# A change to a kernel

A Trainium2 kernel in raw Bass. Each change is traced through the code before it is run; then its result is given, and at the end why.

## The inputs

From the reference program:

~~~python
kernel_name = 'mk_prb_d1_jaxref_r8_17d34e'
~~~

The reference program's inputs, by name, type and shape:

~~~text
L0_attn_hidden_states: float32 [1, 1024, 256]
L0_attn_Wq: float32 [256, 256]
L0_attn_Wk: float32 [256, 256]
L0_attn_Wv: float32 [256, 256]
L0_attn_Wo: float32 [256, 256]
L0_attn_splat_positions: float32 [16, 8, 16]
L0_attn_splat_directions: float32 [16, 8, 16]
L0_attn_splat_log_scales: float32 [16, 8]
L0_attn_splat_log_amplitudes: float32 [16, 8]
L0_attn_directional_strength: float32 []
L0_attn_position_sensitivity: float32 []
L0_attn_gsa_strength: float32 []
L0_ffn_input_ids: int32 [4, 128]
L0_ffn_gate_w: float32 [16, 256]
L0_ffn_gate_b: float32 [16]
L0_ffn_W1: float32 [16, 176, 256]
L0_ffn_W3: float32 [16, 176, 256]
L0_ffn_W2: float32 [16, 256, 176]
L0_ffn_Ws1: float32 [176, 256]
L0_ffn_Ws3: float32 [176, 256]
L0_ffn_Ws2: float32 [256, 176]
~~~

## The kernel

This version passes the check below. Parts that the changes do not touch are left out, as marked.

~~~python
from contextlib import ExitStack
import concourse.bass as bass
from concourse import mybir
def bass_splat_attention_moe_layer(nc, x, wqkvo, positions, directions, log_scales, log_amplitudes,
                                   strength, sensitivity, gsa_gate, gate_w, gate_b,
                                   w13, w2, ws13, ws2, out):
    f32, bf16, u32 = mybir.dt.float32, mybir.dt.bfloat16, mybir.dt.uint32
    ALU, ACT, AX = mybir.AluOpType, mybir.ActivationFunctionType, mybir.AxisListType
    T, D = x.shape
    P = 128
    NT = T // P
    KD = D // P
    H, NS, HD = 16, 8, 16
    E, I, CAP = 16, 176, 128
    I2 = I // 2
    CH = 512
    NC = T // CH
    TC = CH // P
    GH = 2
    NG = H // GH
    GW = GH * HD
    SPL = 3
    WB, XB, YB = 3, 2, 2
    QB = 3
    RUNS = [(0, 0, 3), (48, 1, 2), (80, 2, 1)]
    KR = HD * 6
    KS = KR + 2
    NEG = -1.0e30
    DUMP = E * CAP
    EPS = 1e-5
    SAFE = 40.0
    SCALE = HD ** -0.5
    xn_d = nc.dram_tensor("xn_scratch", (T, D), f32).ap()
    ids_d = nc.dram_tensor("ids_scratch", (DUMP + 2 * T, 1), u32).ap()
    ye_d = nc.dram_tensor("ye_scratch", (E * CAP, D), f32).ap()
    gap_d = nc.dram_tensor("gap_scratch", (NG, 2, GH, T), bf16).ap()
    ctx = ExitStack()
    with ctx:
        def sb(name, shape, dt):
            return ctx.enter_context(nc.sbuf_tensor(name, shape, dt))
        def sem(name):
            return ctx.enter_context(nc.semaphore(name))
        acc = sb("acc", [P, NT, D], f32)
        xx = sb("xx", [P, 2, NT * D], f32)
        xn = xx[:, 0, :].rearrange("p (n d) -> p n d", d=D)
        xnT = xx[:, 1, :].rearrange("p (k t) -> p k t", k=KD)
        gath = xx[:, :, :].rearrange("p k (n d) -> p k n d", d=D)
        wt = sb("wt", [P, 4, KD, D], f32)
        xe = wt[:, 0, :, :]
        ye = wt[:, 1, :, :]
        xeT = wt[:, 2, 0, :].rearrange("p (k c) -> p k c", k=KD)
        v_full = sb("v_full", [P, NT, H, 2 * HD], f32)
        stage = [sb(f"stage{n}", [KS, QB if n < 2 else 2, GH, T], bf16) for n in range(4)]
        qs, ks, fq, fk = stage
        arena_p = sb("arena_p", [P, 6, 1024], f32)
        arena_o = sb("arena_o", [P, 4, T], f32)
        rest_ = sb("rest", [P, 2, T], f32)
        split = sb("split", [P, 4, SPL, 2, T], bf16)
        sq = [split[:, 2 + s, :, :, :].rearrange("p b c t -> p (b c t)").bitcast(f32)[:, 0:KD * T]
              .rearrange("p (m t) -> p m t", m=KD) for s in range(2)]
        qk_half = [arena_p[:, 0:2, :], xx[:, 0, :].rearrange("p (s t) -> p s t", s=2)]
        feat = arena_o[:, :, :].rearrange("p (s m) t -> p s m t", s=2)
# ... lines 63 to 83 left out
        ident_b = sb("ident_b", [P, P], bf16)
        mask_t = sb("mask_t", [P, P], bf16)
        mask_n = sb("mask_n", [P, P], bf16)
        upper = sb("upper", [P, P], bf16)
        ones_b = sb("ones_b", [P, P], bf16)
# ... lines 89 to 120 left out
        ps = ctx.enter_context(nc.psum_tensor("ps", [P, 8, CH], f32))
        psb = ps[:, :, :].rearrange("p b n -> p (b n)").bitcast(bf16).rearrange("p (b n) -> p b n", b=8)
        par_in, wqk_in, wvo_in, gate_in, ws_in = (sem(n) for n in ("par_in", "wqk_in", "wvo_in", "gate_in", "ws_in"))
        consts, ones_set, ones_in = sem("consts"), sem("ones_set"), sem("ones_in")
# ... lines 125 to 127 left out
        xn_ready, par_exp, gw_ready, gate_dve, gate_act = (sem(n) for n in ("xn_ready", "par_exp", "gw_ready", "gate_dve", "gate_act"))
        ohs_ready, slots_ready, v_done = sem("ohs_ready"), sem("slots_ready"), sem("v_done")
        first_part, squares, features = sem("first_part"), sem("squares"), sem("features")
        part_done = [sem(f"part_done{n}") for n in range(8)]
        pro_full = sem("pro_full")
        xn_out, ids0_out, ids_out, ids_in = sem("xn_out"), sem("ids0_out"), sem("ids_out"), sem("ids_in")
        qk_in = [sem(f"qk_in{n}") for n in range(QB)]
        f_in = [sem(f"f_in{n}") for n in range(2)]
        aux_full, aux_free = sem("aux_full"), sem("aux_free")
        std_ready, std_exp, gsa_ready, gsa_exp = sem("std_ready"), sem("std_exp"), sem("gsa_ready"), sem("gsa_exp")
        acc_full, acc_free = sem("acc_full"), sem("acc_free")
        o_ready = sem("o_ready")
        shift_in = [sem(f"shift_in{n}") for n in range(NC)]
        mhl_ready = sem("mhl_ready")
        xe_in = [sem(f"xe_in{n}") for n in range(XB)]
        w_in = [sem(f"w_in{n}") for n in range(WB)]
        th_ready = sem("th_ready")
        ye_out = [sem(f"ye_out{n}") for n in range(YB)]
        gath_in = [sem(f"gath_in{n}") for n in range(NT)]
# ... lines 147 to 155 left out
        PRO = [("xnT", (k, tq)) for tq in range(NC) for k in range(KD)]
# ... lines 157 to 159 left out
        EMPTIES = {"xnT": "act", "par": "dve", "gate": "dve", "proj": "act", "feat": "act", "v": "v"}
        PB = 5
        pro_act, pro_dve = sem("pro_act"), sem("pro_dve")
        emptied = []
        for n, (kind, _) in enumerate(PRO):
            who = EMPTIES[kind]
            emptied.append(({"act": pro_act, "dve": pro_dve, "v": v_done}[who], 1 + sum(EMPTIES[k] == who for k, _ in PRO[:n])))
        N_ACT = sum(EMPTIES[k] == "act" for k, _ in PRO)
        N_DVE = sum(EMPTIES[k] == "dve" for k, _ in PRO)
        def emptied_at(task):
            return emptied[PRO.index(task)][1]
        SPLIT_ORDER = [(0, 0), (1, 0), (0, 1), (1, 1), (2, 0), (2, 1), (3, 0), (3, 1)]
        POOL_THIRDS = (6, 7, 2, 3)
        def factor(n, m):
            return C1 if (n, m) == (2, 0) else 1.0
        def rest_buf(at):
            return rest_[:, at % 2, :] if at < 4 else arena_p[:, at - 2, :]
        def half_of(n, m):
            return qk_half[m][:, n, :] if n < 2 else feat[:, n - 2, m, :]
        PAIRS = [(ic, 2 * p) for ic in range(NC) for p in range((ic + 1) * TC // 2)]
        NP = len(PAIRS)
        NU = 2 * NP
        NSLOT = 4 * NP
        max0 = [("max2", (h,)) for h in range(GH)] + [("max", (h, it, 0)) for h in range(GH) for it in range(2, TC)]
        max1 = [("max", (h, it, pc)) for h in range(GH) for it in range(TC, NT) for pc in range(2)]
        def spread(tasks, first, last):
            return [(first + (last + 1 - first) * n // len(tasks), t) for n, t in enumerate(tasks)]
        def slotted(*lists):
            slots = [[] for _ in range(NSLOT)]
            for entries in lists:
                for at, t in entries:
                    slots[at].append(t)
            return slots
        ROUTE = 8
        SG = 4
        G0, G1 = 2, 6
        EG = E // (G1 - G0)
        def spread_late(tasks, first, last):
            late = [n for n in range(first, last + 1) if n % 4]
            return [(late[len(late) * n // len(tasks)], t) for n, t in enumerate(tasks)]
        maxima = spread_late(max0, 0, 6) + [(9, ("shift", 0))] + spread_late(max1, 7, 20) + [(22, ("shift", 1))]
        LATER = 8
        first_rest = [(n // 2, ("pre", t)) for n, t in enumerate(max1[LATER:])] + [(4, ("pre", ("shift", 1)))]
        first_maxima = spread_late(max0, 5, 9) + [(12, ("shift", 0))] + spread_late(max1, 10, 20) + [(22, ("shift", 1))]
        def chain(tasks, at):
            return [(n + 12 * (f // 2), (k, at + f)) for f in range(4) for k, n in tasks[f % 2]]
        SHARED = ((("sgu", 2), ("shT", 5), ("sy", 6)), (("sgu", 7), ("shT", 9), ("sy", 10)))
        EXPERT = ((("xT", 0), ("gu", 2), ("hT", 5), ("y", 6)), (("xT", 5), ("gu", 7), ("hT", 9), ("y", 10)))
        PLAN = []
# ... lines 209 to 231 left out
        END = [("oT", 1), ("rows", (1, 1)), ("out", (TC, 1)), ("out", (TC + 2, 1))]
        PRE0 = max0 + [("shift", 0)]
        PRE1 = max1[0:LATER]
        AB = 3
        UNBANKED = ("add", "route")
        CUM = 4
# ... lines 238 to 244 left out
        assert len(order_of) == len(sequence)
        def place(g, task):
            n = order_of[g, task]
            return 5 + n % AB, n + 1
        def group_of(kind, e):
            return e // SG if kind in ("sgu", "shT", "sy") else G0 + e // EG
        def count_of(kind, e):
            return place(group_of(kind, e), (kind, e))[1]
        def shape_of(ic, jb):
            off = max(0, jb * P - ic * CH)
            return off, jb // TC == ic
        N_QK, N_F = 12, 19
        def load_qk_row(eng, g, b, j, done):
            n, h = j // 6, j % 6 // 3
            row, part, num = RUNS[j % 3]
            head = g * GH + h
            m, p0 = head * HD // P, head * HD % P
            src = split[p0:p0 + HD, 0, part:part + 1, m, :].to_broadcast((HD, num, T)) if n == 0 else split[p0:p0 + HD, 1, 0:num, m, :]
            eng.dma_start(stage[n][row:row + num * HD, b, h, :], src).then_inc(done, 16)
        def load_feature_row(eng, g, b, j, done):
            if j < 12:
                h, w = j // 6, j % 2
                row, part, num = RUNS[j % 6 // 2]
                p0 = (g * GH + h) * NS
                eng.dma_start(fq[row + w:row + num * HD:2, b, h, :],
                              split[p0:p0 + NS, 2, part:part + 1, w, :].to_broadcast((NS, num, T))).then_inc(done, 16)
            elif j < 18:
                h = (j - 12) // 3
                row, part, num = RUNS[j % 3]
                p0 = (g * GH + h) * NS
                eng.dma_start(fk[row:row + num * HD, b, h, :],
                              split[p0:p0 + NS, 3, 0:num, :, :].rearrange("p s w t -> p (s w t)")).then_inc(done, 16)
            else:
                eng.dma_start(fq[KR:KS, b, :, :], gap_d[g:g + 1, :, :, :].rearrange("o s h t -> (o s) h t")).then_inc(done, 16)
        @block.gpsimd
        def _(pool):
            steps = [0]
            def link(ins):
                steps[0] += 1
                ins.then_inc(pool_step, 1)
                pool.wait_ge(pool_step, steps[0])
            def select(t, op, fill, base, pattern, mult):
                return nc.gpsimd.affine_select(out=t, in_=t, compare_op=op, fill=fill, base=base,
                                               pattern=pattern, channel_multiplier=mult)
# ... lines 289 to 292 left out
            link(nc.gpsimd.memset(zero_i[:, :], 0))
            for half in range(2):
                rows = blockm[64 * half:64 * half + 64, :, :]
                link(select(rows, ALU.is_ge, 0.0, 0, [[-NS, 8], [0, HD]], 1))
                ins = select(rows, ALU.is_ge, 0.0, NS - 1, [[NS, 8], [0, HD]], -1)
                ins.then_inc(block_ready, 1)
                pool.wait_ge(block_ready, half + 1)
            nc.gpsimd.memset(ones_b[:, :], 1.0).then_inc(ones_set, 1)
            pool.wait_ge(ones_set, 1)
            nc.gpsimd.memset(fq[KR:KS, 0, :, :], 0.0).then_inc(ones_set, 1)
            pool.wait_ge(ones_set, 2)
            nc.gpsimd.memset(ident_b[:, :], 0.0)
            nc.gpsimd.memset(mask_t[:, :], 0.0)
            nc.gpsimd.memset(mask_n[:, :], 0.0)
            link(nc.gpsimd.memset(upper[:, :], 1.0))
            select(ident_b[:, :], ALU.not_equal, 1.0, 0, [[-1, P]], 1)
            select(mask_t[:, :], ALU.is_ge, NEG, 0, [[1, P]], -1)
            select(mask_n[:, :], ALU.is_ge, NEG, 0, [[-1, P]], 1)
            link(select(upper[:, :], ALU.is_gt, 0.0, 0, [[1, P]], -1))
            pool.dma_start(ids_d[0:DUMP, :].rearrange("(e c) o -> e (c o)", c=CAP), zero_i[:, :]).then_inc(ids0_out, 16)
            def third_of(at):
                n, m = SPLIT_ORDER[at]
                pool.wait_ge(second_rest, at + 1)
                pool.wait_ge(second_part, at + 1)
                nc.gpsimd.tensor_tensor(split[:, n, 2, m, :], rest_buf(at), split[:, n, 1, m, :],
                                        ALU.subtract).then_inc(part_done[at], 1)
            pool.wait_ge(xn_ready, NT)
            nc.gpsimd.memset(v_full[:, :, :, HD:], 1.0)
# ... lines 321 to 324 left out
            link(nc.gpsimd.iota(iota_s[:, :, :], [[0, NT], [CAP, E]], base=0, channel_multiplier=0,
                                allow_small_or_imprecise_dtypes=True))
            nc.gpsimd.tensor_copy(dump[:, :, :], iota_i[:, :, :]).then_inc(consts, 1)
            for at in POOL_THIRDS:
                if at == POOL_THIRDS[2]:
                    pool.wait_ge(late_thirds, 1)
                third_of(at)
            def gather(e):
                nc.gpsimd.indirect_dma_start(
                    out=xe[:, e % XB, :], out_offset=None, in_=xn_d[:, :],
                    in_offset=bass.IndirectOffsetOnAxis(ap=ids_sb[:, e:e + 1], axis=0)).then_inc(xe_in[e % XB], 16)
# ... lines 336 to 346 left out
            pool.wait_ge(xn_out, 16)
            pool.wait_ge(pro_full, len(PRO))
            for e in range(XB):
                gather(e)
            for e in range(XB, E):
                pool.wait_ge(aux_full, count_of("xT", e - XB))
                gather(e)
            for b in range(YB):
                pool.wait_ge(ye_out[b], 16 * (E // YB))
            pool.wait_ge(aux_full, count_of("sgu", NT - 1))
            for at in (2, 3):
                pool.wait_ge(part_done[at], 1)
            for n in range(NT):
                for k in range(2):
# ... lines 361 to 364 left out
        def _(sp):
            w_v = wqkvo.rearrange("w (k p) d -> p w k d", p=P)
            for n in range(NC):
                sp.dma_start(acc[:, n * TC:(n + 1) * TC, :],
                             x[n * CH:(n + 1) * CH, :].rearrange("(n p) d -> p n d", p=P)).then_inc(x_in[n], 16)
            for w in range(2):
                sp.dma_start(wt[:, w, :, :], w_v[:, w, :, :]).then_inc(wqk_in, 16)
            for w in range(2, 4):
                sp.dma_start(wt[:, w, :, :], w_v[:, w, :, :]).then_inc(wvo_in, 16)
            sp.wait_ge(ones_set, 2)
            for t in (ks, fk):
                sp.dma_start(t[KR:KS, :, :, :].rearrange("p r h t -> p (r h t)"), ones_b[0:t.shape[1] * 32, :]).then_inc(ones_in, 16)
            sp.dma_start(gap_d.rearrange("g s h t -> s g (h t)"),
                         fq[KR:KS, 0:1, :, :].rearrange("s o h t -> s o (h t)").to_broadcast((2, NG, GH * T))).then_inc(zeros_out, 16)
            sp.wait_ge(xn_ready, NT)
            sp.dma_start(xn_d.rearrange("(n p) d -> p n d", p=P), xn).then_inc(xn_out, 16)
            def shift_rows(g, ic, to):
                sp.wait_ge(aux_free, place(g, ("shift", ic))[1])
                for h in range(GH):
                    sp.dma_start(qs[KR:KS, to % QB, h, ic * CH:(ic + 1) * CH],
                                 mT[h * 2 * TC:(h + 1) * 2 * TC, ic, :]).then_inc(shift_in[ic], 16)
            for j in range(N_QK):
                if j % 6 == 0:
                    sp.wait_ge(part_done[j // 6], 1)
                load_qk_row(sp, 0, 0, j, qk_in[0])
            for j in range(N_QK):
                load_qk_row(sp, 1, 1, j, qk_in[1])
            sp.dma_start(w13_sb[:, WB - 1, :, :], ws13.rearrange("(k p) i -> p k i", p=P)).then_inc(ws_in, 16)
            sp.wait_ge(wide_ready, 1)
            sp.wait_ge(zeros_out, 16)
            sp.wait_ge(ones_in, 32)
            needed = sp.value_load(wide[0:1, 0:1], min_val=0, max_val=1)
            with sp.If(needed > 0):
                for at in range(8):
                    sp.wait_ge(part_done[at], 1)
                for g in range(NG):
                    sp.wait_ge(own_turned, g + 1)
                    sp.nop(nofuse=True)
                    for j in range(N_QK):
                        load_qk_row(sp, g, QB - 1, j, own_in)
# ... lines 405 to 413 left out
            for at in range(4, 6):
                sp.wait_ge(part_done[at], 1)
            for j in range(12):
                load_feature_row(sp, 0, 0, j, f_in[0])
            shift_rows(-1, 0, 0)
            for at in range(6, 8):
                sp.wait_ge(part_done[at], 1)
            for j in range(12, N_F - 1):
                load_feature_row(sp, 0, 0, j, f_in[0])
            sp.dma_start(w2_sb[:, WB - 1, :, :], ws2.rearrange("(k p) d -> p k d", p=I2)).then_inc(ws_in, 16)
            def expert_in(e):
                sp.dma_start(w13_sb[:, e % WB, :, :], w13[e, :, :].rearrange("(k p) i -> p k i", p=P)).then_inc(w_in[e % WB], 16)
                sp.dma_start(w2_sb[:, e % WB, :, :], w2[e, :, :].rearrange("(k p) d -> p k d", p=I2)).then_inc(w_in[e % WB], 16)
            for g in range(NG):
                for at, tasks in enumerate(PLAN[g]):
                    for kind, a in tasks:
# ... lines 430 to 433 left out
                        elif kind == "y":
                            sp.wait_ge(aux_free, count_of("y", a))
                            sp.dma_start(ye_d[a * CAP:(a + 1) * CAP, :], ye[:, a % YB, :]).then_inc(ye_out[a % YB], 16)
                            if a + WB < E:
# ... lines 438 to 441 left out
                                expert_in(e)
                        elif (kind, a) == ("sy", NT - 1):
                            sp.wait_ge(aux_free, count_of("sy", NT - 1))
                            expert_in(WB - 1)
                    if g and at == 0:
                        sp.wait_ge(gsa_ready, g * NU)
                    if g + 1 < NG:
                        for j in range(2 * at, min(2 * at + 2, N_F)):
                            load_feature_row(sp, g + 1, (g + 1) % 2, j, f_in[(g + 1) % 2])
                    if g + 2 < NG and 0 <= at - 10 < N_QK:
                        if at == 10 and g == 1:
                            for late in (2, 3):
                                sp.wait_ge(part_done[late], 1)
                        load_qk_row(sp, g + 2, (g + 2) % QB, at - 10, qk_in[(g + 2) % QB])
            for g, n in ((NG - 1, 0), (NG - 1, 2), (NG, TC), (NG, TC + 2)):
                sp.wait_ge(aux_free, place(g, ("out", (n, 2 if n < TC else 1)))[1])
                sp.dma_start(out[n * P:(n + 2) * P, :].rearrange("(n p) d -> p n d", p=P), acc[:, n:n + 2, :]).then_inc(y_out, 16)
            sp.wait_ge(y_out, 16 * 4)
        @block.scalar
        def _(act):
            A = nc.scalar.activation
            for dst, src in ((pos[:, :], positions), (dire[:, :], directions), (LS, log_scales), (LA, log_amplitudes)):
                act.dma_start(dst, src).then_inc(par_in, 16)
            for dst, src in ((PS, sensitivity), (DS, strength), (GG, gsa_gate)):
                act.dma_start(dst, src.to_broadcast((P, 1))).then_inc(par_in, 16)
            act.dma_start(gw_sb[:, :, :], gate_w.rearrange("(k p) e -> p k e", p=P)).then_inc(gate_in, 16)
            act.dma_start(gb_sb[:, 0, :], gate_b.to_broadcast((P, E))).then_inc(gate_in, 16)
            act.wait_ge(var_ready, 1)
            A(vstd[:, 1, :], vstd[:, 0, :], ACT.Sqrt).then_inc(var_root, 1)
            def evacuate(task):
# ... lines 472 to 475 left out
                if kind == "xnT":
                    k, tq = a
                    A(xnT[:, k, tq * CH:(tq + 1) * CH], b, ACT.Copy).then_inc(pro_act, 1)
                elif kind == "proj":
                    s, m, tc = a
                    if a == (0, 1, 0):
                        act.wait_ge(xn_out, 16)
                    A(sq[s][:, m, tc * CH:(tc + 1) * CH], b, ACT.Square).then_inc(squares, 1)
                    A(qk_half[m][:, s, tc * CH:(tc + 1) * CH], b, ACT.Copy).then_inc(pro_act, 1)
                elif kind == "feat":
                    s, tc, w = a
                    A(feat[:, s, w, tc * CH:(tc + 1) * CH], b, ACT.Exp if w == 0 else ACT.Tanh,
                      bias=BG if w == 0 else BD).then_inc(pro_act, 1)
                else:
                    A(v_full[:, 2 * a:2 * a + 2, :, 0:HD].rearrange("p n h d -> p (n h) d"),
                      b.rearrange("p (n d) -> p n d", d=HD), ACT.Copy).then_inc(v_done, 1)
            def part0(at):
                n, m = SPLIT_ORDER[at]
                if n < 2:
                    act.wait_ge(pro_act, emptied_at(("proj", (n, m, 1))))
                elif m == 0:
                    act.wait_ge(pro_act, emptied_at(("feat", (n - 2, 1, 0))))
                else:
                    act.wait_ge(features, n - 1)
                A(split[:, n, 0, m, :], half_of(n, m), ACT.Copy, scale=factor(n, m)).then_inc(first_part, 1)
            def part1(at):
                n, m = SPLIT_ORDER[at]
                act.wait_ge(second_rest, at + 1)
                A(split[:, n, 1, m, :], rest_buf(at), ACT.Copy).then_inc(second_part, 1)
            for tq in range(NC):
                for k in range(KD):
# ... lines 507 to 551 left out
            for at in range(4, 8):
                act.wait_ge(part_done[at], 1)
            for g in range(NG):
                for p, (ic, jb) in enumerate(PAIRS):
                    for turn in range(4):
# ... lines 557 to 560 left out
                        to = probs0[:, p % 2, s, :, off:CH] if var == 0 else probs1[:, s, :, off:CH]
                        A(to, ps[:, 1 + 2 * s:3 + 2 * s, off:CH], ACT.Exp, scale=SCALE).then_inc(done, 1)
                        for kind, a in PLAN[g][4 * p + turn]:
                            if kind in ("gu", "sgu"):
                                bank, count = place(g, (kind, a))
                                act.wait_ge(aux_full, count)
                                A(th, ps[:, bank, 0:I], ACT.Tanh, scale=0.5).then_inc(th_ready, 1)
        @block.tensor
        def _(pe):
            M = nc.tensor.matmul
            pe.wait_ge(ident_ready, 1)
            def prologue(n):
# ... lines 573 to 612 left out
                        else:
                            last = M(b[half, :], gT[:, 2, half], qk_half[m][:, s, cols], start=True, stop=True)
                else:
                    pe.wait_ge(wvo_in, 32)
                    for i in range(2):
                        for k in range(KD):
                            last = M(b[:, i * D:(i + 1) * D], xnT[:, k, (2 * a + i) * P:(2 * a + i + 1) * P],
                                     wt[:, 2, k, :], start=k == 0, stop=k == KD - 1)
                last.then_inc(pro_full, 1)
            def aux(g, t, pr):
                kind, a = t
                if kind == "add" or (kind == "route" and a != CUM):
                    return
                bank, count = place(g, t)
                b = ps[:, bank, :]
                if count > AB:
                    pe.wait_ge(aux_free, count - AB)
                if kind == "max2":
                    for it in range(2):
                        n0, n1 = it * P, it * 2 * P + P
                        M(b[:, n0:n1], qs[0:KR, pr, a[0], it * P:(it + 1) * P], ks[0:KR, pr, a[0], 0:(it + 1) * P],
                          start=True, stop=False)
                        ins = M(b[:, n1 - P:n1], ident_b[:, :], mask_n[:, :], start=False, stop=True)
                elif kind == "max":
                    h, it, pc = a
                    n0, n1 = pc * CH, min((it + 1) * P, (pc + 1) * CH)
                    diag = n1 == (it + 1) * P
                    lhs = qs[0:KR, pr, h, it * P:(it + 1) * P]
                    ins = M(b[:, 0:n1 - n0], lhs, ks[0:KR, pr, h, n0:n1], start=True, stop=not diag)
                    if diag:
                        ins = M(b[:, n1 - n0 - P:n1 - n0], ident_b[:, :], mask_n[:, :], start=False, stop=True)
                elif kind == "shift":
                    pe.wait_ge(mhl_ready, (g + 1) * NC + (a + 1))
                    ins = nc.tensor.transpose(psb[0:2 * GH * TC, bank, 0:P],
                                              mhl[:, a, :, :, :].rearrange("p h s c -> p (h s c)"), ident_b[:, :])
                elif kind == "route":
                    pe.wait_ge(ohs_ready, 1)
                    M(b[:, 0:NT * E], upper[:, :], ohs[:, :, :].rearrange("p n e -> p (n e)"), start=True, stop=False)
                    for tl in range(NT - 1):
                        left = NT - 1 - tl
                        ins = M(b[:, (tl + 1) * E:NT * E].rearrange("p (n e) -> p n e", e=E), ones_b[:, :],
# ... lines 654 to 658 left out
                elif kind in ("gu", "sgu"):
                    if kind == "gu":
                        pe.wait_ge(aux_free, count_of("xT", a))
                        pe.wait_ge(w_in[a % WB], (a // WB + 1) * 32)
                    else:
# ... lines 664 to 668 left out
                elif kind in ("hT", "shT"):
                    pe.wait_ge(aux_free, count_of(kind.replace("hT", "gu"), a))
                    for c in range(2):
                        ins = nc.tensor.transpose(b[0:I2, c * P:(c + 1) * P], hh[:, c * I2:(c + 1) * I2], ident[:, :])
                elif kind in ("y", "sy"):
                    pe.wait_ge(aux_free, count_of(kind.replace("y", "hT"), a))
                    wb = a % WB if kind == "y" else WB - 1
                    for c in range(2):
# ... lines 677 to 681 left out
                elif kind == "rows":
                    k, tq = a
                    pe.wait_ge(o_ready, NG // 2 * NC if k == 0 else (NG - 1) * NC + tq + 1)
                    for i in range(TC):
                        ins = nc.tensor.transpose(b[:, i * P:(i + 1) * P], o_nat[:, tq * TC + i, k * P:(k + 1) * P], ident[:, :])
                else:
# ... lines 688 to 690 left out
                    for kk in halves:
                        at = NG // 2 if kk == 0 else NG - 1 if tq == 0 else NG
                        pe.wait_ge(aux_free, place(at, ("rows", (kk, tq)))[1])
                    for i in range(2):
                        for kk in halves:
                            ins = M(b[:, i * D:(i + 1) * D], oT[:, kk, (n + i) * P:(n + i + 1) * P], wt[:, 3, kk, :],
                                    start=kk == halves[0], stop=kk == halves[-1])
                ins.then_inc(aux_full, 1)
            def std(g, p, s):
                ic, jb = PAIRS[p]
                pr = g % QB
                off, diag = shape_of(ic, jb + s)
                if s == 0 and jb == 0:
                    pe.wait_ge(shift_in[ic], (g + 1) * 32)
                before = g * NU + (2 * (p - 1) + s + 1)
                if before > 0:
                    pe.wait_ge(gsa_exp, before)
                for h in range(GH):
                    b = ps[:, 1 + 2 * s + h, :]
                    ins = M(b[:, off:CH], ks[:, pr, h, (jb + s) * P:(jb + s + 1) * P],
                            qs[:, pr, h, ic * CH + off:(ic + 1) * CH], start=True, stop=not diag)
                    if diag:
                        ins = M(b[:, off:off + P], ident_b[:, :], mask_t[:, :], start=False, stop=True)
                ins.then_inc(std_ready, 1)
            def splat(g, p, s):
                ic, jb = PAIRS[p]
                pr = g % 2
                off, _ = shape_of(ic, jb + s)
                pe.wait_ge(std_exp, g * NU + (2 * p + s + 1))
                for h in range(GH):
                    ins = M(ps[:, 1 + 2 * s + h, off:CH], fk[:, pr, h, (jb + s) * P:(jb + s + 1) * P],
                            fq[:, pr, h, ic * CH + off:(ic + 1) * CH], start=False, stop=True,
                            skip_group_check=True)
                ins.then_inc(gsa_ready, 1)
            def pv(g, p):
                ic, jb = PAIRS[p]
                if jb == 0 and g * NC + ic > 0:
                    pe.wait_ge(acc_free, g * NC + ic)
                for s in range(2):
                    off, _ = shape_of(ic, jb + s)
# ... lines 731 to 738 left out
                if end:
                    ins.then_inc(acc_full, 1)
            n_v = PRO.index(("v", 0))
            for n in range(n_v):
                prologue(n)
            pe.wait_ge(wide_ready, 1)
            pe.wait_ge(pro_act, N_ACT)
            pe.wait_ge(consts, 1)
            needed = pe.value_load(wide[0:1, 0:1], min_val=0, max_val=1)
            with pe.If(needed > 0):
                pe.wait_ge(pro_dve, N_DVE)
                with pe.Fori(0, NG) as g:
                    pe.wait_ge(own_in, (g + 1) * (16 * (N_QK + N_F - 1)))
                    for n in range(GH * NT):
                        h, it = divmod(n, NT)
                        cols = [(pc, pc * CH, min((it + 1) * P, (pc + 1) * CH)) for pc in range(it // TC + 1)]
                        pe.wait_ge(own_read, g * (GH * NT) + (n + 1))
                        for pc, n0, n1 in cols:
                            diag = n1 == (it + 1) * P
                            ins = M(ps[:, 1 + pc, 0:n1 - n0], qs[0:KR, QB - 1, h, it * P:(it + 1) * P], ks[0:KR, QB - 1, h, n0:n1],
                                    start=True, stop=not diag)
                            if diag:
                                ins = M(ps[:, 1 + pc, n1 - n0 - P:n1 - n0], ident_b[:, :], mask_n[:, :], start=False, stop=True)
                        ins.then_inc(own_plain, 1)
                        pe.wait_ge(own_plain_read, g * (GH * NT) + (n + 1))
                        for pc, n0, n1 in cols:
                            ins = M(ps[:, 1 + pc, 0:n1 - n0], fq[0:KR, 1, h, it * P:(it + 1) * P], fk[0:KR, 1, h, n0:n1],
                                    start=False, stop=True, skip_group_check=True)
                        ins.then_inc(own_full, 1)
                    pe.wait_ge(own_split, g + 1)
                    nc.tensor.transpose(psb[0:2 * GH * NT, 3, 0:P], own_hl[:, :, :, :].rearrange("p s h n -> p (s h n)"),
                                        ident_b[:, :]).then_inc(own_turned, 1)
                    pe.wait_ge(own_rows, g + 1)
            pe.wait_ge(qk_in[0], 16 * N_QK)
            for t in max0:
                aux(-1, t, 0)
            prologue(n_v)
            prologue(n_v + 1)
            aux(-1, ("shift", 0), 0)
            prologue(n_v + 2)
            prologue(n_v + 3)
            for t in PRE1:
                aux(-1, t, 0)
            pe.wait_ge(pro_dve, N_DVE)
            pe.wait_ge(v_done, NT // 2)
            pe.wait_ge(ones_in, 32)
            std(0, 0, 0)
            std(0, 0, 1)
            for g in range(NG):
                pr = g % 2
                for p in range(NP):
                    def slot(n):
                        for t in PLAN[g][4 * p + n]:
                            if t[0] == "pre":
                                aux(-1, t[1], 0)
                                continue
                            if t[0] in ("max", "max2"):
                                pe.wait_ge(qk_in[(g + 1) % QB], ((g + 1) // QB + 1) * (16 * N_QK))
                            aux(g, t, (g + 1) % QB)
                    if p:
# ... lines 799 to 802 left out
                    if p == 0:
                        pe.wait_ge(f_in[pr], (g // 2 + 1) * (16 * N_F))
                    splat(g, p, 0)
                    slot(1)
                    splat(g, p, 1)
                    slot(2)
                    for s in range(2):
                        if p + 1 < NP:
                            std(g, p + 1, s)
                        elif g + 1 < NG:
                            if s == 0:
                                pe.wait_ge(qk_in[(g + 1) % QB], ((g + 1) // QB + 1) * (16 * N_QK))
                            std(g + 1, 0, s)
                        if s == 0:
# ... lines 817 to 821 left out
        def _(dve):
            V = nc.vector
            steps = [0]
            def link(ins):
                steps[0] += 1
                ins.then_inc(dve_step, 1)
                dve.wait_ge(dve_step, steps[0])
            def tt(out, a, b, op):
                return V.tensor_tensor(out, a, b, op)
            def rest_of(at):
                n, m = SPLIT_ORDER[at]
                dve.wait_ge(first_part, at + 1)
                if 2 <= at < 4:
                    dve.wait_ge(part_done[at - 2], 1)
                V.scalar_tensor_tensor(out=rest_buf(at), in0=half_of(n, m), scalar=factor(n, m),
                                       in1=split[:, n, 0, m, :], op0=ALU.mult, op1=ALU.subtract).then_inc(second_rest, 1)
            def third_of(at):
                n, m = SPLIT_ORDER[at]
                dve.wait_ge(second_rest, at + 1)
                dve.wait_ge(second_part, at + 1)
                tt(split[:, n, 2, m, :], rest_buf(at), split[:, n, 1, m, :], ALU.subtract).then_inc(part_done[at], 1)
            for t in range(NT):
                dve.wait_ge(x_in[t // TC], 16)
# ... lines 845 to 892 left out
            G = [g[:, :, :] for g in g_]
            R = [r_[:, n, :] for n in range(16)]
            def row(r):
                return r.unsqueeze(2).to_broadcast((P, NT, E))
            n = PRO.index(("par", 0))
            dve.wait_ge(pro_full, n + 1)
            V.reduce_sum(bound[:, 0:H], ps[0:1, n % PB, 3 * P:4 * P].rearrange("p (h n) -> p h n", n=NS), AX.X)
            V.tensor_copy(gT, ps[:, n % PB, 0:3 * P].rearrange("p (w c) -> p w c", w=3)).then_inc(pro_dve, 1)
            dve.wait_ge(pro_dve, 1)
            link(V.reduce_max(bound[:, H:H + 1], bound[:, 0:H], AX.X))
            V.tensor_scalar(wide[:, :], bound[:, H:H + 1], SAFE / SCALE, None, ALU.is_gt).then_inc(wide_ready, 1)
            def gate():
                dve.wait_ge(pro_dve, 2)
                V.scalar_tensor_tensor(out=G[1], in0=G[0], scalar=-1.0, in1=G[0], op0=ALU.mult, op1=ALU.max).then_inc(gate_dve, 1)
                V.tensor_scalar(G[5], G[0], 0.0, None, ALU.max)
            def plus_one():
                dve.wait_ge(gate_act, 1)
                V.tensor_scalar(G[3], G[2], 1.0, None, ALU.add).then_inc(gate_dve, 1)
                dve.wait_ge(gate_dve, 2)
                link(V.tensor_scalar(G[6], G[3], -1.0, None, ALU.add))
                link(V.tensor_scalar(G[7], G[6], 0.0, None, ALU.is_equal))
                link(tt(G[6], G[6], G[7], ALU.add))
                V.reciprocal(G[8], G[6])
                link(tt(G[9], G[7], G[2], ALU.mult))
                link(tt(G[8], G[8], G[2], ALU.mult))
            def softplus():
                dve.wait_ge(gate_act, 2)
                link(tt(G[8], G[8], G[4], ALU.mult))
                link(tt(G[8], G[8], G[9], ALU.add))
                tt(G[11], G[8], G[5], ALU.add).then_inc(gate_dve, 1)
            choose, score, oh = G[11], G[10], [G[2], G[5]]
            def top(k):
                link(V.reduce_max(R[0], choose, AX.X))
                link(tt(G[1], choose, row(R[0]), ALU.is_ge))
                link(tt(G[1], G[1], iota_r[:, :, :], ALU.mult))
                link(V.reduce_max(R[1], G[1], AX.X))
                link(tt(oh[k], G[1], row(R[1]), ALU.is_equal))
            def taken(k):
                link(tt(G[1], oh[k], score, ALU.mult))
                link(V.reduce_sum(R[2 + k], G[1], AX.X))
# ... lines 933 to 1037 left out
            def evac(of, ic):
                dve.wait_ge(acc_full, of * NC + ic + 1)
                V.tensor_copy(pv_sb[:, :], ps[:, 0, :]).then_inc(acc_free, 1)
            def product(s):
                dve.wait_ge(pro_act, emptied_at(("feat", (s, 1, 1))))
                gs, dr = feat[:, s, 0, :], feat[:, s, 1, :]
                if s == 0:
                    V.scalar_tensor_tensor(out=dr, in0=gs, scalar=C2, in1=dr, op0=ALU.mult, op1=ALU.mult).then_inc(features, 1)
                else:
                    tt(dr, gs, dr, ALU.mult).then_inc(features, 1)
# ... lines 1048 to 1111 left out
_INS = ["x", "wqkvo", "positions", "directions", "log_scales", "log_amplitudes", "strength", "sensitivity",
        "gsa_gate", "gate_w", "gate_b", "w13", "w2", "ws13", "ws2"]
def kernel(**inputs):
# ... lines 1115 to 1118 left out
    def a(name):
        return np.asarray(inputs[name])
    def c(v):
        return np.ascontiguousarray(v)
# ... lines 1123 to 1144 left out
    for name in _INS:
        v = c(laid[name])
        arrays[f"in_{name}_dram"] = v
        args.append(nc.dram_tensor(f"in_{name}_dram", v.shape, mb.dt.from_np(v.dtype), kind="ExternalInput").ap())
    out = nc.dram_tensor("out_dram", (x.shape[1], x.shape[2]), mb.dt.from_np(x.dtype), kind="ExternalOutput").ap()
# ... lines 1150 to 1153 left out
~~~

## The check

Each version is built for the chip and then run in the instruction-level simulator with its race detector on. The run must end, and the outputs must be finite and agree with the reference within bounds. A version can fail by a data race, a semaphore race, a deadlock, NaN or inf, wrong values, a read of memory that it has not written, or a refusal by the build. The simulator fills memory that was never written with NaN and refuses most reads of bytes that still belong to an earlier tile.

## Change 1, to the kernel above

~~~diff
--- before.py
+++ after.py
@@ -25,6 +25,11 @@
     RUNS = [(0, 0, 3), (48, 1, 2), (80, 2, 1)]
     KR = HD * 6
     KS = KR + 2
+    QK_RUNS = [[(0, 0, 0, 2), (32, 1, 0, 2), (64, 0, 2, 1), (80, 2, 0, 1)],
+               [(64, 0, 0, 2), (96, 1, 0, 2), (32, 0, 2, 1), (48, 2, 0, 1)]]
+    QK_ALL = [slice(0, KS), slice(0, 128)]
+    QK_TOP = [slice(0, 64), slice(64, 128)]
+    QK_SHIFT = [slice(KR, KS), slice(0, 2)]
     NEG = -1.0e30
     DUMP = E * CAP
     EPS = 1e-5
@@ -50,7 +55,7 @@
         ye = wt[:, 1, :, :]
         xeT = wt[:, 2, 0, :].rearrange("p (k c) -> p k c", k=KD)
         v_full = sb("v_full", [P, NT, H, 2 * HD], f32)
-        stage = [sb(f"stage{n}", [KS, QB if n < 2 else 2, GH, T], bf16) for n in range(4)]
+        stage = [sb(f"stage{n}", [P, QB, GH, T] if n < 2 else [KS, 2, GH, T], bf16) for n in range(4)]
         qs, ks, fq, fk = stage
         arena_p = sb("arena_p", [P, 6, 1024], f32)
         arena_o = sb("arena_o", [P, 4, T], f32)
@@ -134,6 +139,7 @@
         qk_in = [sem(f"qk_in{n}") for n in range(QB)]
         f_in = [sem(f"f_in{n}") for n in range(2)]
         aux_full, aux_free = sem("aux_full"), sem("aux_free")
+        rows_clear = sem("rows_clear")
         std_ready, std_exp, gsa_ready, gsa_exp = sem("std_ready"), sem("std_exp"), sem("gsa_ready"), sem("gsa_exp")
         acc_full, acc_free = sem("acc_full"), sem("acc_free")
         o_ready = sem("o_ready")
@@ -180,8 +186,8 @@
         NP = len(PAIRS)
         NU = 2 * NP
         NSLOT = 4 * NP
-        max0 = [("max2", (h,)) for h in range(GH)] + [("max", (h, it, 0)) for h in range(GH) for it in range(2, TC)]
-        max1 = [("max", (h, it, pc)) for h in range(GH) for it in range(TC, NT) for pc in range(2)]
+        max0 = [("max2", (h,)) for h in range(GH)] + [("max", (h, it, 0)) for it in range(2, TC) for h in range(GH)]
+        max1 = [("max", (h, it, pc)) for it in range(TC, NT) for pc in range(2) for h in range(GH)]
         def spread(tasks, first, last):
             return [(first + (last + 1 - first) * n // len(tasks), t) for n, t in enumerate(tasks)]
         def slotted(*lists):
@@ -196,7 +202,7 @@
         EG = E // (G1 - G0)
         def spread_late(tasks, first, last):
             late = [n for n in range(first, last + 1) if n % 4]
-            return [(late[len(late) * n // len(tasks)], t) for n, t in enumerate(tasks)]
+            return [(late[len(late) * (n // GH * GH) // len(tasks)], t) for n, t in enumerate(tasks)]
         maxima = spread_late(max0, 0, 6) + [(9, ("shift", 0))] + spread_late(max1, 7, 20) + [(22, ("shift", 1))]
         LATER = 8
         first_rest = [(n // 2, ("pre", t)) for n, t in enumerate(max1[LATER:])] + [(4, ("pre", ("shift", 1)))]
@@ -253,13 +259,13 @@
         def shape_of(ic, jb):
             off = max(0, jb * P - ic * CH)
             return off, jb // TC == ic
-        N_QK, N_F = 12, 19
+        N_QK, N_F = 16, 19
+        ROWS_QK = [(n, h) + run for n in range(2) for h in range(GH) for run in QK_RUNS[h]]
         def load_qk_row(eng, g, b, j, done):
-            n, h = j // 6, j % 6 // 3
-            row, part, num = RUNS[j % 3]
+            n, h, row, part, first, num = ROWS_QK[j]
             head = g * GH + h
             m, p0 = head * HD // P, head * HD % P
-            src = split[p0:p0 + HD, 0, part:part + 1, m, :].to_broadcast((HD, num, T)) if n == 0 else split[p0:p0 + HD, 1, 0:num, m, :]
+            src = split[p0:p0 + HD, 0, part:part + 1, m, :].to_broadcast((HD, num, T)) if n == 0 else split[p0:p0 + HD, 1, first:first + num, m, :]
             eng.dma_start(stage[n][row:row + num * HD, b, h, :], src).then_inc(done, 16)
         def load_feature_row(eng, g, b, j, done):
             if j < 12:
@@ -299,6 +305,8 @@
                 pool.wait_ge(block_ready, half + 1)
             nc.gpsimd.memset(ones_b[:, :], 1.0).then_inc(ones_set, 1)
             pool.wait_ge(ones_set, 1)
+            for t in (qs, ks):
+                nc.gpsimd.memset(t[0:32, :, 1, :], 0.0).then_inc(rows_clear, 1)
             nc.gpsimd.memset(fq[KR:KS, 0, :, :], 0.0).then_inc(ones_set, 1)
             pool.wait_ge(ones_set, 2)
             nc.gpsimd.memset(ident_b[:, :], 0.0)
@@ -371,9 +379,12 @@
                 sp.dma_start(wt[:, w, :, :], w_v[:, w, :, :]).then_inc(wqk_in, 16)
             for w in range(2, 4):
                 sp.dma_start(wt[:, w, :, :], w_v[:, w, :, :]).then_inc(wvo_in, 16)
+            sp.wait_ge(rows_clear, 2)
             sp.wait_ge(ones_set, 2)
-            for t in (ks, fk):
-                sp.dma_start(t[KR:KS, :, :, :].rearrange("p r h t -> p (r h t)"), ones_b[0:t.shape[1] * 32, :]).then_inc(ones_in, 16)
+            for h in range(GH):
+                for b in range(QB):
+                    sp.dma_start(ks[QK_SHIFT[h], b, h, :], ones_b[0:16, :]).then_inc(ones_in, 16)
+            sp.dma_start(fk[KR:KS, :, :, :].rearrange("p r h t -> p (r h t)"), ones_b[0:64, :]).then_inc(ones_in, 16)
             sp.dma_start(gap_d.rearrange("g s h t -> s g (h t)"),
                          fq[KR:KS, 0:1, :, :].rearrange("s o h t -> s o (h t)").to_broadcast((2, NG, GH * T))).then_inc(zeros_out, 16)
             sp.wait_ge(xn_ready, NT)
@@ -381,18 +392,18 @@
             def shift_rows(g, ic, to):
                 sp.wait_ge(aux_free, place(g, ("shift", ic))[1])
                 for h in range(GH):
-                    sp.dma_start(qs[KR:KS, to % QB, h, ic * CH:(ic + 1) * CH],
+                    sp.dma_start(qs[QK_SHIFT[h], to % QB, h, ic * CH:(ic + 1) * CH],
                                  mT[h * 2 * TC:(h + 1) * 2 * TC, ic, :]).then_inc(shift_in[ic], 16)
             for j in range(N_QK):
-                if j % 6 == 0:
-                    sp.wait_ge(part_done[j // 6], 1)
+                if j % (N_QK // 2) == 0:
+                    sp.wait_ge(part_done[j // (N_QK // 2)], 1)
                 load_qk_row(sp, 0, 0, j, qk_in[0])
             for j in range(N_QK):
                 load_qk_row(sp, 1, 1, j, qk_in[1])
             sp.dma_start(w13_sb[:, WB - 1, :, :], ws13.rearrange("(k p) i -> p k i", p=P)).then_inc(ws_in, 16)
             sp.wait_ge(wide_ready, 1)
             sp.wait_ge(zeros_out, 16)
-            sp.wait_ge(ones_in, 32)
+            sp.wait_ge(ones_in, 16 * (GH * QB + 1))
             needed = sp.value_load(wide[0:1, 0:1], min_val=0, max_val=1)
             with sp.If(needed > 0):
                 for at in range(8):
@@ -619,29 +630,38 @@
                             last = M(b[:, i * D:(i + 1) * D], xnT[:, k, (2 * a + i) * P:(2 * a + i + 1) * P],
                                      wt[:, 2, k, :], start=k == 0, stop=k == KD - 1)
                 last.then_inc(pro_full, 1)
+            def maxima_of_heads(g, t, pr):
+                kind, a = t
+                places = [place(g, (kind, (h,) + a[1:])) for h in range(GH)]
+                if places[1][1] > AB:
+                    pe.wait_ge(aux_free, places[1][1] - AB)
+                blocks = [(0, 0, P, 0), (1, 0, 2 * P, P)] if kind == "max2" else [(a[1], a[2] * CH, min((a[1] + 1) * P, (a[2] + 1) * CH), 0)]
+                for it, n0, n1, at in blocks:
+                    diag, last = n1 == (it + 1) * P, it == blocks[-1][0]
+                    for h in range(GH):
+                        rows, b = QK_TOP[h], ps[:, places[h][0], :]
+                        ins = M(b[:, at:at + n1 - n0], qs[rows, pr, h, it * P:(it + 1) * P], ks[rows, pr, h, n0:n1],
+                                start=True, stop=not diag)
+                        if last and not diag:
+                            ins.then_inc(aux_full, 1)
+                    for h in range(GH if diag else 0):
+                        end = at + n1 - n0
+                        ins = M(ps[:, places[h][0], end - P:end], ident_b[:, :], mask_n[:, :], start=False, stop=True)
+                        if last:
+                            ins.then_inc(aux_full, 1)
             def aux(g, t, pr):
                 kind, a = t
                 if kind == "add" or (kind == "route" and a != CUM):
+                    return
+                if kind in ("max2", "max"):
+                    if a[0] == 0:
+                        maxima_of_heads(g, t, pr)
                     return
                 bank, count = place(g, t)
                 b = ps[:, bank, :]
                 if count > AB:
                     pe.wait_ge(aux_free, count - AB)
-                if kind == "max2":
-                    for it in range(2):
-                        n0, n1 = it * P, it * 2 * P + P
-                        M(b[:, n0:n1], qs[0:KR, pr, a[0], it * P:(it + 1) * P], ks[0:KR, pr, a[0], 0:(it + 1) * P],
-                          start=True, stop=False)
-                        ins = M(b[:, n1 - P:n1], ident_b[:, :], mask_n[:, :], start=False, stop=True)
-                elif kind == "max":
-                    h, it, pc = a
-                    n0, n1 = pc * CH, min((it + 1) * P, (pc + 1) * CH)
-                    diag = n1 == (it + 1) * P
-                    lhs = qs[0:KR, pr, h, it * P:(it + 1) * P]
-                    ins = M(b[:, 0:n1 - n0], lhs, ks[0:KR, pr, h, n0:n1], start=True, stop=not diag)
-                    if diag:
-                        ins = M(b[:, n1 - n0 - P:n1 - n0], ident_b[:, :], mask_n[:, :], start=False, stop=True)
-                elif kind == "shift":
+                if kind == "shift":
                     pe.wait_ge(mhl_ready, (g + 1) * NC + (a + 1))
                     ins = nc.tensor.transpose(psb[0:2 * GH * TC, bank, 0:P],
                                               mhl[:, a, :, :, :].rearrange("p h s c -> p (h s c)"), ident_b[:, :])
@@ -707,8 +727,9 @@
                     pe.wait_ge(gsa_exp, before)
                 for h in range(GH):
                     b = ps[:, 1 + 2 * s + h, :]
-                    ins = M(b[:, off:CH], ks[:, pr, h, (jb + s) * P:(jb + s + 1) * P],
-                            qs[:, pr, h, ic * CH + off:(ic + 1) * CH], start=True, stop=not diag)
+                    rows = QK_ALL[h]
+                    ins = M(b[:, off:CH], ks[rows, pr, h, (jb + s) * P:(jb + s + 1) * P],
+                            qs[rows, pr, h, ic * CH + off:(ic + 1) * CH], start=True, stop=not diag)
                     if diag:
                         ins = M(b[:, off:off + P], ident_b[:, :], mask_t[:, :], start=False, stop=True)
                 ins.then_inc(std_ready, 1)
@@ -745,6 +766,7 @@
             pe.wait_ge(pro_act, N_ACT)
             pe.wait_ge(consts, 1)
             needed = pe.value_load(wide[0:1, 0:1], min_val=0, max_val=1)
+            OWN = [slice(0, KR), QK_ALL[1]]
             with pe.If(needed > 0):
                 pe.wait_ge(pro_dve, N_DVE)
                 with pe.Fori(0, NG) as g:
@@ -755,7 +777,7 @@
                         pe.wait_ge(own_read, g * (GH * NT) + (n + 1))
                         for pc, n0, n1 in cols:
                             diag = n1 == (it + 1) * P
-                            ins = M(ps[:, 1 + pc, 0:n1 - n0], qs[0:KR, QB - 1, h, it * P:(it + 1) * P], ks[0:KR, QB - 1, h, n0:n1],
+                            ins = M(ps[:, 1 + pc, 0:n1 - n0], qs[OWN[h], QB - 1, h, it * P:(it + 1) * P], ks[OWN[h], QB - 1, h, n0:n1],
                                     start=True, stop=not diag)
                             if diag:
                                 ins = M(ps[:, 1 + pc, n1 - n0 - P:n1 - n0], ident_b[:, :], mask_n[:, :], start=False, stop=True)
@@ -781,7 +803,7 @@
                 aux(-1, t, 0)
             pe.wait_ge(pro_dve, N_DVE)
             pe.wait_ge(v_done, NT // 2)
-            pe.wait_ge(ones_in, 32)
+            pe.wait_ge(ones_in, 16 * (GH * QB + 1))
             std(0, 0, 0)
             std(0, 0, 1)
             for g in range(NG):
~~~

### Trace

1. The hunks in order.
- Constants: `QK_RUNS`, `QK_ALL`, `QK_TOP` and `QK_SHIFT` are added.
- `stage`: `qs` and `ks` grow from 98 to 128 partitions.
- A semaphore `rows_clear` is added.
- `max0` and `max1` become head-minor.
- `spread_late` puts the two heads of a pair in one slot.
- `N_QK` goes from 12 to 16, and `load_qk_row` reads `ROWS_QK`.
- Pool clears `t[0:32, :, 1, :]` of `qs` and `ks`.
- SP waits for `rows_clear` and issues seven DMAs of ones.
- `shift_rows` writes `QK_SHIFT[h]`. The first loads wait every 8 rows, and `ones_in` is awaited at a new count.
- PE gets `maxima_of_heads`, which covers both heads in paired banks. `std` and the own path get new row slices.

2. Sizes. `NT=8` follows from the `out` tuples (0, 2, TC, TC+2, two tiles each), and `rest_buf` equates `T` with the 1024 columns of `arena_p`. So T=1024, NC=2, TC=4, and D=256 with KD=2. H=16 and GH=2 give NG=8. `PAIRS` has 2 pairs for ic=0 and 4 for ic=1, so NP=6, NU=12 and `NSLOT = 4 * NP` = 24.

3. Row layout. Head 0 has rows 0–31 (q part 0 with k parts 0,1), 32–63 (q part 1 with k parts 0,1), 64–79 (q0·k2), 80–95 (q2·k0) and 96–97 for the shift. Head 1 has 64–95, 96–127, 32–47, 48–63 and shift rows 0–1. Each run writes `num*HD` rows: 32, 32, 16, 16. These are the same six products as `RUNS` gave. Does `QK_TOP` lose anything by leaving out q0·k2 and q2·k0? The maximum is only subtracted as a shift through rows that `std` multiplies in, with a ones column in `v_full`, so a slightly different shift should cancel.

4. Are rows 2–31 of head 1 written before PE reads 0:128? Pool does `memset(t[0:32, :, 1, :], 0.0).then_inc(rows_clear, 1)` twice. SP's `wait_ge(rows_clear, 2)` comes before the DMAs of ones, and PE waits for all of those before `std(0, 0, 0)`. Only the full two increments meet the wait. The ones DMA into `ks` rows 0–1 follows the clear, and so does every shift DMA. In the own path PE waits for `own_in`, fed by SP after its `ones_in` wait, and `qs` rows 0–1 of buffer 2 are still zero there. This suspicion closes.

5. Ones count. GH*QB = 6 DMAs of 2×1024 elements each take 16×128 of `ones_b`. `fk` takes 2×4096 = 64×128. Seven times 16 is 112, and both waits ask for `16 * (GH * QB + 1)` = 112. The printed waits agree.

6. Operand legality and space. The matmul operands start at partitions 0 or 64, which are row-tile starts the Trainium skill's TensorE page allows. Bytes per partition of `qs` and `ks` do not change (QB*GH*T bf16), so no space is added.

7. Can paired row tiles share a PSUM bank? `place` gives bank `5 + n % 3`. A pair that is adjacent in the sequence gets two distinct banks. `spread_late` for `max0` over 0..6 has late=[1,2,3,5,6] and places the pairs at indices 0, 1, 3. `first_rest` pairs by `n // 2`. The lines that build `order_of` are left out, but these lists keep pairs adjacent. The PE wait `places[1][1] - AB` needs only tasks up to n-2 freed, so it cannot wait on itself. A bank is reused only after `aux_free`. The mask matmul uses all rows and follows in the same bank. On the PSUM page of the Trainium skill, the collision between TensorE writes is between different row tiles in one bank; here the 64-row pairs go to different banks.

8. Semaphore steps in `maxima_of_heads`. For max2, block it=0 has last=False and block it=1 has last=True, so each head increments once. For a non-diagonal `max`, each head increments on its only matmul. For a diagonal one, each increments on its mask. PE matmuls complete in order, so `aux_full` reaches n+1 and then n+2 as the counts ask. The head-1 task returns without doing anything. The DVE consumer is left out.

9. Loads of groups 0 and 1. `for j in range(N_QK)` issues 16 DMAs into each of `qk_in[0]` and `qk_in[1]`: 256 each. The `j % 8` test waits for `part_done[0]` at j=0 and `part_done[1]` at j=8, matching n=0 and n=1 of `SPLIT_ORDER` at m=0. PE's `wait_ge(qk_in[0], 16 * N_QK)` is met.

10. Loads of groups 2 and up. SP runs `for at, tasks in enumerate(PLAN[g])`, and the unchanged line is `if g + 2 < NG and 0 <= at - 10 < N_QK`, with one `load_qk_row(..., at - 10, ...)` per slot. At at=10 it loads row 0, at at=17 row 7, at at=23 row 13. Rows 14 and 15 need at=24 and at=25. Does `PLAN[g]` have them? The lines that fill `PLAN` are left out, but `slotted` returns `NSLOT` = 24 lists. ACT and PE index `4 * p + turn` up to 23, and the printed placements end at 22 (`chain`: 10+12; `("shift", 1)` at 22). With 12 rows the old range was at=10..21, inside 24. With 16 it overruns by two.

11. Consequence. In g=0, SP puts only 14 of group 2's DMAs on `qk_in[2]`: 224. In g=1, before the first `max2` task, PE executes `pe.wait_ge(qk_in[(g + 1) % QB], ((g + 1) // QB + 1) * (16 * N_QK))`, that is `qk_in[2]` ≥ 256. Could a later load supply the missing 32? The next DMAs on `qk_in[2]` are for group 5, issued in SP's g=3. SP at g=2, at=0 waits for `gsa_ready` ≥ 24, and PE raises `gsa_ready` only by `splat` in g=1, which lies behind the blocked wait. The own path's loads go to `own_in`, so they do not help. Nothing supplies the rest, and the engines stop.

12. Would another fault come first? PE never reaches the group-2 matmuls that would read the unloaded rows 32–63 of head 1's `ks` (rows 14 and 15 are n=1, h=1, runs at 32 and 48), since the semaphore holds it. No ordering fault was found in steps 4 to 8. The hang in g=1 is certain on every schedule if `PLAN[g]` has `NSLOT` slots. Expected result: a deadlock, with PE waiting on `qk_in[2]` at 224 of 256 and SP waiting on `gsa_ready`.

Verdict before the run: it deadlocks (chance of passing: 4 in 100).

### Result

The version deadlocked.

~~~text
DeadlockException: Deadlock detected!
simulate(): machine quiescent with 23 timeline(s) still parked — deadlock:
  core 0 I-1246: parked on SemWait { wait: SyncWait { sync_type: semaphore, id: 145, ant_name: Some("aux_full"), wait_mode: sem_ge_imm, wait_value: Some(67), wait_reg: None }, receive_overhead_ns: 8 }
  core 0 I-176: parked on SemWait { wait: SyncWait { sync_type: semaphore, id: 145, ant_name: Some("aux_full"), wait_mode: sem_ge_imm, wait_value: Some(101), wait_reg: None }, receive_overhead_ns: 8 }
  core 0 I-2326: parked on SemWait { wait: SyncWait { sync_type: semaphore, id: 142, ant_name: Some("qk_in2"), wait_mode: sem_ge_imm, wait_value: Some(256), wait_reg: None }, receive_overhead_ns: 12 }
[cut]
~~~

## Trying a fix

Steps 10 and 11 found it: the wait on `qk_in2` for 256 is theirs, fourteen loads giving 224. The two `aux_full` waits, 67 and 101, likely follow; the message is cut after them. Two rows per slot from slot 10 supplies all sixteen and keeps the `part_done` wait first.

~~~diff
--- before.py
+++ after.py
@@ -460,9 +460,10 @@
                         for j in range(2 * at, min(2 * at + 2, N_F)):
                             load_feature_row(sp, g + 1, (g + 1) % 2, j, f_in[(g + 1) % 2])
-                    if g + 2 < NG and 0 <= at - 10 < N_QK:
+                    if g + 2 < NG and 0 <= at - 10 < N_QK // 2:
                         if at == 10 and g == 1:
                             for late in (2, 3):
                                 sp.wait_ge(part_done[late], 1)
-                        load_qk_row(sp, g + 2, (g + 2) % QB, at - 10, qk_in[(g + 2) % QB])
+                        for j in range(2 * (at - 10), 2 * (at - 10) + 2):
+                            load_qk_row(sp, g + 2, (g + 2) % QB, j, qk_in[(g + 2) % QB])
             for g, n in ((NG - 1, 0), (NG - 1, 2), (NG, TC), (NG, TC + 2)):
                 sp.wait_ge(aux_free, place(g, ("out", (n, 2 if n < TC else 1)))[1])
~~~

Slots 10 to 17 now issue sixteen rows, so `qk_in[2]` reaches 256 and every later group gets its full count. The overwritten buffer belonged to group g-1, whose reads precede the `gsa_ready` wait at slot 0, so issuing rows sooner adds no race. The remaining risk is a fault the hang hid in later groups, such as the order of the paired maxima against left-out `PLAN` and DVE lines. The printed counts make that unlikely. Chance of passing: 85 in 100.

The patched version passed the check.

The pass confirms that the sixteen rows per group arrive in time; the patched version was not run on a chip. The patch cures the fault: it adds no wait and gives up no part of the change. The forecast's "belonged to group g-1" fails for g=0, where `if g and at == 0` makes no `gsa_ready` wait and buffer 2 had served only the own path. The `aux_full` reading rests on left-out lines.

## Why change 1 failed

The rule comes from the code: a wait never ends when the increments that can be issued before it passes add up to less than its value. The later loads on that semaphore, for group 5, come only after the wait.

The passing kernel had 12 rows in slots 10 to 21, so all fitted into the slots of a group. A chip would hang too, since group 2's last two DMAs are absent from the program.

The trace in hindsight. The forecast was right, and steps 10 and 11 decided it. One place is overstated: step 11's "by `splat` in g=1, which lies behind the blocked wait". In g=1 `splat(g, p, 0)` stands before `slot(1)`, and `maxima` starts at slot 1, so the first splat likely runs; the full 24 still cannot be reached. Step 12's "SP waiting on `gsa_ready`" is unproven: SP likely stops in `shift_rows` for g=1, at `aux_free`. Step 10 rested on the left-out `PLAN` lines, inferred from `NSLOT`; the failing wait and the patched version's pass support it. That pass supports steps 4 to 8 in the simulator only.

To carry over. When a change raises the number of DMAs that a loop spreads one per slot, count the slots left after the starting offset, and compare increments issued with the value the consumer waits for.
